# Two-layer relational graph convolution with edge messages, normalisation and root product

A Trainium2 kernel in raw Bass, and a series of changes to it. Each change is traced through the code, then its result is given.

Edges are cut into tiles of `T` = 127, and groups of up to four tiles are run through both layers; the printed assertions admit only `NC` = 49 node chunks and `NG` = 99 groups. GpSimd gathers source rows into `hb`, ScalarE normalises them in layer 0 and forms messages in `mt`, VectorE builds masks and the same-node matrices `sm`, and TensorE computes products into `ps_y` and node sums into `ps_o`. ScalarE copies products to `yb`, puts the carry from the previous group into its row 0, and copies the sums to `ob`, from which they are scattered into a DRAM accumulator. After each layer's edges, a loop over node chunks adds the root product; in layer 1 some chunks (`OWN_FIRST`) have that product computed ahead and parked in free SBUF until `add_held` adds it. Every engine has its own stream, and counting semaphores such as `o_ps`, `y_ps`, `own_ps` and `held_added` order them.

## The inputs

The reference program's inputs, by name, type and shape:

~~~text
x: float32 [50000, 128]
src: int32 [50000]
dst: int32 [50000]
edge_attr_128: float32 [50000, 128]
edge_type_8: int32 [50000]
L0_gnn_weight: float32 [2, 8, 128, 128]
L0_gnn_root: float32 [2, 128, 128]
L0_gnn_bias: float32 [2, 128]
L0_gnn_bn_gamma: float32 [2, 128]
L0_gnn_bn_beta: float32 [2, 128]
~~~

## The kernel

This version passes the check below. Parts that the changes do not touch are left out, as marked.

~~~python
import math
import concourse.bass as bass
from concourse import mybir
from contextlib import ExitStack
P = 128
FP32 = mybir.dt.float32
I32 = mybir.dt.int32
U32 = mybir.dt.uint32
BF16 = mybir.dt.bfloat16
ALU = mybir.AluOpType
ACT = mybir.ActivationFunctionType
BN_EPS = 1e-5
LN_EPS = 1e-5
def wait(eng, sem, value):
    if value > 0:
        eng.wait_ge(sem, value)
class Chain:
    def __init__(self, eng, sem):
        self.eng, self.sem, self.count = eng, sem, 0
    def mark(self, instruction):
        instruction.then_inc(self.sem, 1)
        self.count += 1
    def join(self):
        self.eng.wait_ge(self.sem, self.count)
    def link(self, instruction):
        self.mark(instruction)
        self.join()
def gnn_kernel(nc, x, src, dst, edge_attr, edge_type, weight, root, bias, gamma, beta, out):
    N, D = x.shape
    E = src.shape[0]
    L, R = weight.shape[0], weight.shape[1]
    assert D == P and edge_attr.shape == (E, D) and L == 2
    CW = 8
    F = -(-N // (P * CW)) * CW
    FE = F
    NC = F // CW
    PV = N - (P - 1) * F
    CR = P * CW
    LASTP = (N - (NC - 1) * CR) // CW
    assert E == N and 0 < PV < F and N == (NC - 1) * CR + LASTP * CW and 96 < LASTP < P
    NROWS = P * (F + 2)
    PADDST = P * (F + 1)
    KEYS = (R + 1) * NROWS
    BIG = float(1 << 22)
    SPARE_ROW = P * F
    T = P - 1
    H = 4
    W4 = H * D
    NT = -(-E // T)
    NTP = -(-NT // P) * P
    NB = NTP // P
    NG = -(-NT // H)
    FULLB = NT // P
    assert NB == FULLB + 1 and T * (P * FULLB) + T < E
    REST = NT - FULLB * P
    ENDW = E - (T * (NT - 1) - 1)
    HB, XB, SM, OB = 20, 4, 3, 4
    LEAD, LAST_LEAD = (20, 9), 7
    SLOTS = 4
    AHEAD = 2
    RING = (HB, 9)
    HELD = [6 * i + 6 for i in range(8)]
    OWN_FIRST = sorted([0, 1, *range(4, 37, 2), 27, 31, 37])
    ZW = 14 * D
    ZN = F * D // ZW
    CZ = -(-((KEYS + P) // P) // ZW)
    KEPT = 38
    EARLY = [c for c in range(NC) if c not in HELD]
    NE = 2 * len(EARLY)
    ES = 7
    RI = 2 * SLOTS
    ROWS = [[c for c in range(NC) if c not in (HELD, OWN_FIRST)[l]] for l in range(2)]
    NR = [len(ROWS[l]) for l in range(2)]
    def own_half(g):
        k = (g - 6) // 2
        return k if g >= 6 and g % 2 == 0 and k < 2 * len(OWN_FIRST) else None
    assert 6 + 2 * 2 * len(OWN_FIRST) <= NG
    WITH_HALF = sorted(list(range(3, NG - 1, 2)) + list(range(26, 26 + 2 * (NE - 48), 2)))
    assert len(WITH_HALF) == NE and WITH_HALF[-1] < NG - 1
    def early_half(g):
        return WITH_HALF.index(g) if g in WITH_HALF else None
    ARENA = KEPT * CW * D
    def tiles(g):
        return [s * NG + g for s in range(H) if s * NG + g < NT]
    ORDER = [(g, t) for g in range(NG) for t in tiles(g)]
    assert sorted(t for g, t in ORDER) == list(range(NT)) and tiles(0) == [s * NG for s in range(H)]
    def sums_done(l, g):
        return l * NT + sum(len(tiles(k)) for k in range(g + 1))
    ctx = ExitStack()
    with ctx:
        def sb(name, shape, dt=FP32):
            return ctx.enter_context(nc.sbuf_tensor(name, shape, dt))
        def sem(name):
            return ctx.enter_context(nc.semaphore(name))
        def dram(name, shape):
            return nc.dram_tensor(name, shape, FP32, kind="Internal").ap()
        h1_tab = dram("h1_rows", [P * F, D])
        hn_tab = dram("hn_rows", [P * F, D])
        acc = [dram(f"acc_{l}", [P * F + NTP * P, D]) for l in range(L)]
        inv_tab = dram("inv_rows", [P * F + 1, 1])
        key_count = dram("key_count", [KEYS + P, 1])
        spill = dram("spill", [P, (NC - KEPT) * CW * D])
        arena = sb("arena", [P, ARENA])
        chunk_mem = sb("chunk_mem", [P, 2 * SLOTS * CW * D])
        used = {"arena": 0, "chunk": 0}
        def part(which, mem, shape, dt=FP32):
            n = math.prod(shape[1:])
            flat = mem[:, used[which]:used[which] + n]
            used[which] += n
            if dt != FP32:
                flat = flat.bitcast(dt)
            if len(shape) == 3:
                flat = flat.rearrange("p (a b) -> p a b", a=shape[1])
            if len(shape) == 4:
                flat = flat.rearrange("p (a b c) -> p a b c", a=shape[1], b=shape[2])
            return flat
        def early(shape, dt=FP32):
            return part("arena", arena, shape, dt)
        def setup(shape, dt=FP32):
            return part("chunk", chunk_mem, shape, dt)
# ... lines 121 to 132 left out
        J = H - 1
# ... lines 134 to 169 left out
        MK = 3
        MKS = (MK, MK - 1)
# ... lines 172 to 174 left out
        def before_mk(shape, dt=FP32):
            return part("mk", mk_mem, shape, dt)
# ... lines 177 to 195 left out
        MT = 4
# ... lines 197 to 202 left out
        flags_from = used["arena"]
        sm = early([P, SM, W4])
        yb = early([P, 2, H, D])
        ob = early([P, OB, H, D])
        hb_from = used["arena"]
# ... lines 208 to 216 left out
        mv = sb("mv", [P, CW, 2])
        ve = sb("ve", [P, CW])
        sd = sb("sd", [P, CW])
        rstd = sb("rstd", [P, 2, CW])
        nmr = sb("nmr", [P, 2, CW])
        xc = chunk_mem[:, 0:SLOTS * CW * D].rearrange("p (s c d) -> p s c d", s=SLOTS, d=D)
        ac = chunk_mem[:, SLOTS * CW * D:2 * SLOTS * CW * D].rearrange("p (s c d) -> p s c d", s=SLOTS, d=D)
        ht = sb("ht", [P, 2, CW * D])
        spare = sb("spare", [P, 2, CW * D])
        eh = spare[:, :, :].rearrange("p a (b c d) -> p (a b) c d", b=2, d=D)
        def eh_at(k):
            s = k % ES
            return eh[:, s, :, :] if s < SLOTS else eh_more[:, s - SLOTS, :, :]
        bstat = sb("bstat", [P, NC * 2, 6])
        bmv = sb("bmv", [P, 2])
        bsd = sb("bsd", [P, 1])
        bsq = sb("bsq", [P, 1])
        brs = sb("brs", [P, 1])
        mean_b = sb("mean_b", [P, 1])
        dev_b = sb("dev_b", [P, 1])
        kept = arena[:, 0:KEPT * CW * D].rearrange("p (k n) -> p k n", k=KEPT)
        assert used["arena"] <= ARENA and used["chunk"] <= 2 * SLOTS * CW * D, used
        def words(a):
            return arena[:, a:a + CW * D]
        ZFREE = 2 * R * D + W4 + 2 * D
        assert ZFREE + CW * D == mk_from and 11 * CW * D >= mk_from + MKS[1] * (R - 1) * W4
        assert 14 * CW * D <= mk_from + MKS[0] * (R - 1) * W4 and hb_from + RING[1] * W4 <= 31 * CW * D and R * D == CW * D
        own_place = {0: words(0), 1: words(ZFREE)}
        own_place.update({c: kept[:, k, :] for c, k in zip((6, 8, 10), (11, 12, 13))})
        own_place.update({c: ac[:, s, :, :].rearrange("p c d -> p (c d)") for s, c in enumerate((4, 12, 14, 16))})
        own_place.update({c: xc[:, s, :, :].rearrange("p c d -> p (c d)") for s, c in enumerate((18, 20, 22, 24))})
        own_place.update({c: kept[:, 31 + k, :] for k, c in enumerate((26, 28, 30, 32, 34, 36, 37))})
        own_place.update({27: spare[:, 0, :], 31: spare[:, 1, :]})
        assert sorted(own_place) == OWN_FIRST
        STOOD = {2: 1, 11: 6, 13: 10, 33: 30, 35: 34}
        def own_at(i):
            return own_place[OWN_FIRST[i]]
        XLATE = ROWS[1].index(25)
        YLATE = 19
        YI = 6
        y_from = hb_from - YI * CW * D
        assert XLATE % SLOTS == 0 and y_from >= YLATE * CW * D and hb_from >= 25 * CW * D
        HELD_SLOTS = [k for k in range(NG - HB, NG) if k % HB % 2 == 0 and k % HB + 1 < HB][:len(HELD)]
        assert len(HELD_SLOTS) == len(HELD)
        def place(l, c):
            return ROWS[l].index(c) % SLOTS
        def late(c):
            return ROWS[1].index(c) >= XLATE
        def rows_at(l, c):
            if l == 0 and c in HELD:
                k = HELD_SLOTS[HELD.index(c)] % HB
                return hb[:, k:k + 2, :, :].rearrange("p s c d -> p (s c) d")
            if l == 1 and not late(c):
                k = 2 * place(1, c)
                return hb[:, k:k + 2, :, :].rearrange("p s c d -> p (s c) d")
            return xc[:, place(l, c), :, :]
        SPILLED = NC - KEPT - 2 - 2 - SLOTS
        assert SPILLED > 0 and SPILLED + 2 <= KEPT
        def acc_at(l, c):
            if l == 1:
                if c < YLATE:
                    return words(y_from + c % YI * CW * D).rearrange("p (c d) -> p c d", d=D)
                return ac[:, (c - YLATE) % SLOTS, :, :]
            s = c % RI
            if s < SLOTS:
                return ac[:, s, :, :]
            return mk_mem[:, (s - SLOTS) * CW * D:(s - SLOTS + 1) * CW * D].rearrange("p (c d) -> p c d", d=D)
        def flat_chunk(mem, s):
            return mem[:, s, :, :].rearrange("p c d -> p (c d)")
        def sums_at(c):
            k = c - KEPT
            if k < 0:
                return kept[:, c, :]
            if k < SPILLED + 2:
                return spare[:, k % 2, :]
            if c < NC - SLOTS:
                return flat_chunk(xc, place(1, c + 2))
            return flat_chunk(ac, (c - YLATE) % SLOTS)
        def spilled(c):
            return 0 <= c - KEPT < SPILLED
        def sums_last(c):
            return kept[:, c - KEPT, :] if spilled(c) else sums_at(c)
        XS = SLOTS + 1
        def x_last(c):
            if c >= SLOTS + SPILLED:
                return sums_last(c - SLOTS).rearrange("p (c d) -> p c d", d=D)
            s = c % SLOTS
            if s < 2:
                return xc[:, place(1, NC - 2 + s), :, :]
            return ht[:, s - 2, :].rearrange("p (c d) -> p c d", d=D)
        assert SPILLED <= SLOTS
        def pb(name):
            return ctx.enter_context(nc.psum_tensor(name, [P, W4], FP32))
        ps_t = [pb("ps_t0"), pb("ps_t1")]
        ps_y = [pb("ps_y0"), pb("ps_y1")]
        ps_o = [pb("ps_o0"), pb("ps_o1")]
        ps_s = [pb("ps_s0"), pb("ps_s1")]
        ps_turn, ps_type = ps_t[0], ps_s
        def own_banks(c):
            return (ps_o, ps_y)[c % 2]
        def sum_banks(c):
            return (ps_s, ps_y, ps_o)[c % 3]
        def owns_done(c):
            return 2 * sum(1 for k in OWN_FIRST if k <= c)
        def keeps_done(c):
            return 2 * sum(1 for k in ROWS[1] if k <= c)
        pool_own = sem("pool_own")
        dve_own = sem("dve_own")
# ... lines 325 to 371 left out
        yb_ready = sem("yb_ready")
        o_ps = sem("o_ps")
        carried = sem("carried")
        join_set = sem("join_set")
# ... lines 376 to 388 left out
        ac_in = [sem(f"ac_in{s}") for s in range(RI)]
        held_added = sem("held_added")
        eh_in = [sem(f"eh_in{s}") for s in range(ES)]
        eh_out = [sem(f"eh_out{s}") for s in range(ES)]
# ... lines 393 to 419 left out
        def row_parts(c):
            return ((0, P),) if c < NC - 1 else ((0, 96), (96, LASTP))
        def row_dma(eng, tile, a, c, semaphore, load):
            n = row_parts(c)[-1][1]
            far = bass.AP(a.tensor, c * CR * D, [[CW * D, n], [1, CW * D]]).rearrange("p (c d) -> p c d", d=D)
            for lo, hi in row_parts(c):
                o, i = (tile[lo:hi], far[lo:hi]) if load else (far[lo:hi], tile[lo:hi])
                eng.dma_start(o, i).then_inc(semaphore, 16)
        def table_dma(eng, tile, a, c, semaphore, load):
            far = bass.AP(a.tensor, c * CR * D, [[CW * D, P], [1, CW * D]])
            near = tile.rearrange("p c d -> p (c d)")
            o, i = (near, far) if load else (far, near)
            eng.dma_start(o, i).then_inc(semaphore, 16)
        def half_rows(k):
            return EARLY[k // 2] * CR + (k % 2) * H
        def rows_of(g):
            return len(tiles(g)) if early_half(g) is None else 2 * H
        def late_chunks(c):
            return sum(1 for k in range(c) if k not in EARLY)
        def rows_count(l, c):
            before = ROWS[0] if l == 1 else ROWS[0][:ROWS[0].index(c) + 1]
            n = sum(16 if k in EARLY else 16 * len(row_parts(k)) for k in before if place(0, k) == place(l, c))
            return n if l == 0 else n + 16 * (ROWS[1].index(c) // SLOTS + 1)
        def turned_count(l, c):
            if l == 0:
                return c + 1
            return NC + sum(1 for k in ROWS[1] if k <= c)
        def slot_uses(gg, ring):
            return gg // ring + 1
        def hb_slot(gg):
            return gg % NG % RING[gg // NG]
        def got_count(gg):
            return 16 * sum(len(tiles(k % NG)) for k in range(gg + 1) if hb_slot(k) == hb_slot(gg))
        def tiles_done(gg, ring):
            return sum(len(tiles(k % NG)) for k in range(gg % ring, gg + 1, ring))
        def out_count(c):
            s = c % SLOTS
            return 16 * (len(range(s, NC, RI)) + sum(len(row_parts(k)) for k in range(s, c + 1, SLOTS)))
        def y_in(c):
            return ac_in[c % YI] if c < YLATE else late_in[(c - YLATE) % SLOTS]
        def y_count(c):
            if c >= YLATE:
                return 16 * (len(range((c - YLATE) % SLOTS, NE, ES)) + (c - YLATE) // SLOTS + 1)
            return 16 * (len(range(c % YI, NC, RI)) + c // YI + 1)
        def all_stored(eng):
            for s in range(RI):
                eng.wait_ge(rows_out[s], 16 * len(range(s, NC, RI)))
        def xb_parts(g):
            ts = tiles(g)
            w = len(ts)
            if g == 0:
                return [(1, 113, 0, 1, 0), (113, P, 0, 1, 112), (0, P, 1, w - 1, T * ts[1] - 1)]
            if ts[-1] == NT - 1:
                return [(0, P, 0, w - 1, T * g - 1), (0, ENDW, w - 1, 1, T * (NT - 1) - 1)]
            return [(0, P, 0, w, T * g - 1)]
        def xb_count(gg):
            return 16 * sum(len(xb_parts(k % NG)) for k in range(gg % XB, gg + 1, XB))
        @block.sync
        def _(sp):
            def tile_rows(near, far, landed):
# ... lines 480 to 486 left out
                sp.dma_start(near[REST - 1:REST, FULLB, 0:ENDW],
                             bass.AP(far.tensor, T * (NT - 1) - 1, [[P, 1], [1, ENDW]])).then_inc(landed, 16)
            sp.wait_ge(blank, 1)
            tile_rows(tm_src, src, src_in)
# ... lines 491 to 500 left out
            def edge_rows(g, l):
                gg = l * NG + g
                wait(sp, t_ready, gg - XB + 1)
                for lo, hi, j, w, e in xb_parts(g):
                    far = bass.AP(edge_attr.tensor, e * D, [[D, hi - lo], [T * NG * D, w], [1, D]])
                    sp.dma_start(xb[lo:hi, gg % XB, j:j + w, :], far).then_inc(xb_in[gg % XB], 16)
# ... lines 507 to 514 left out
            def half_out(k):
                sp.wait_ge(eh_ready, k + 1)
                sp.dma_start(bass.AP(hn_tab.tensor, half_rows(k) * D, [[CW * D, P], [1, H * D]]),
                             eh_at(k).rearrange("p c d -> p (c d)")).then_inc(eh_out[k % ES], 16)
            for l in range(L):
# ... lines 520 to 544 left out
                def node_rows(k):
# ... lines 546 to 549 left out
                    elif l == 1 and XLATE <= k < XLATE + SLOTS:
                        sp.wait_ge(held_added, owns_done((18, 20, 22, 24)[k - XLATE]))
                    elif k >= SLOTS:
                        sp.wait_ge(hT_ps, turned_count(l, ROWS[l][k - SLOTS]))
                    table_dma(sp, rows_at(l, c), (hn_tab, h1_tab)[l], c, xc_in[s], True)
                if l == 0:
# ... lines 556 to 558 left out
                    for s in range(ES):
                        sp.wait_ge(eh_out[s], 16 * len(range(s, NE, ES)))
                for k in range(SLOTS):
                    node_rows(k)
                sp.wait_ge(joined, 16 * (l + 1))
                for c in range(NC):
# ... lines 565 to 571 left out
                    else:
                        if YI <= c < YLATE:
                            sp.wait_ge(sT_ps, NC + c - YI + 1)
                        elif YLATE <= c < YLATE + SLOTS:
                            sp.wait_ge(held_added, owns_done((4, 12, 14, 16)[c - YLATE]))
                        elif c >= YLATE + SLOTS:
                            sp.wait_ge(sT_ps, NC + c - SLOTS + 1)
# ... lines 579 to 599 left out
        def _(pool):
# ... lines 601 to 612 left out
            def at(ap):
                return bass.IndirectOffsetOnAxis(ap=ap, axis=0)
            def gather(g, t, l):
                gg = l * NG + g
                if t == g:
                    if g >= RING[l]:
                        pool.wait_ge(tr_ps, gg - RING[l] + 1)
                pool.indirect_dma_start(out=hb[:, hb_slot(gg), t // NG, :], out_offset=None, in_=(x, h1_tab)[l],
                                        in_offset=at(src_t[:, t:t + 1])).then_inc(got[hb_slot(gg)], 16)
# ... lines 622 to 630 left out
            def scatter_alone(g, t, l):
                gg = l * NG + g
                j = t // NG
                if j > 0:
                    pool.wait_ge(scat_out[gg % OB], 16 * (tiles_done(gg, OB) - len(tiles(g)) + j))
                elif gg > 0:
                    pool.wait_ge(scat_out[(gg - 1) % OB], 16 * tiles_done(gg - 1, OB))
                scatter(g, t, l, True)
            def gathers_before(n, l):
                first, least = LEAD[l] * H, LAST_LEAD * H
                return min(NT, first + n * (NT - first) // (NT - least))
            def join_streams(l):
                for s in range(OB):
                    last = max(k for k in range((l + 1) * NG) if k % OB == s)
                    pool.wait_ge(scat_out[s], 16 * tiles_done(last, OB))
                pool.wait_ge(join_at_ready, 1)
                pool.wait_ge(join_ready, l + 1)
                pool.indirect_dma_start(out=acc[l], out_offset=at(join_at[:, 0:1]), in_=join_sum[:, :], in_offset=None,
                                        bounds_check=N - 1, oob_is_err=False, compute_op=ALU.add).then_inc(joined, 16)
# ... lines 650 to 684 left out
        def _(dve):
# ... lines 686 to 755 left out
            def scan(to, same, add, initial, way):
                return v.tensor_tensor_scan(to[:, way], same[:, way], add[:, way], initial, ALU.mult, ALU.add)
# ... lines 758 to 805 left out
                def over_equal(col, weights, how, val, n):
                    dve.wait_ge(keyb_ps, n + 1)
                    slow.link(v.tensor_scalar(same_key[:, :], ps_t[n % 2][:, 0:D], col, None, ALU.is_equal))
                    dve.sem_inc(keyb_read, 1)
                    slow.link(v.tensor_tensor_reduce(out=junk[:, :], in0=same_key[:, :], in1=weights[:, :], scale=1.0, scalar=0.0,
                                                     op0=ALU.mult, op1=how, accum_out=val))
# ... lines 812 to 832 left out
            def counts_in():
                dve.wait_ge(inv_ps, 1)
                own.link(v.tensor_copy(inv_t[:, :], ps_t[1][:, :]))
                own.link(v.memset(inv_t[0:1, :], 1.0))
# ... lines 837 to 841 left out
            def flat(ap):
                return ap.rearrange("p c d -> p (c d)")
# ... lines 844 to 859 left out
            def group_scales(g):
                w = rows_of(g)
                wait(dve, h_ready, g - 1)
                dve.wait_ge(sd_ready, g + 1)
                own.link(v.reciprocal(rstd[:, g % 2, 0:w], sd[:, 0:w]))
                v.scalar_tensor_tensor(nmr[:, g % 2, 0:w], mv[:, 0:w, 0], -1.0, rstd[:, g % 2, 0:w],
                                       ALU.mult, ALU.mult).then_inc(rs_ready, 1)
# ... lines 867 to 892 left out
            def same_node(g, l):
                gg = l * NG + g
                if gg >= SM:
                    k = gg - SM
                    dve.wait_ge(o_ps, sums_done(k // NG, k % NG))
                for t in tiles(g):
                    c = slice(t // NG * D, (t // NG + 1) * D)
# ... lines 900 to 912 left out
            def join_rows():
                dve.wait_ge(join_to_ps, 1)
                v.tensor_copy(join_at[:, :], ps_t[1][0:J, 0:1]).then_inc(join_at_ready, 1)
            for l in range(L):
# ... lines 917 to 933 left out
                def row_stats(c):
                    dve.wait_ge(held_in, 16 * sum(len(row_parts(k)) for k in HELD))
                    for j in range(CW):
                        own.mark(v.bn_stats(st6[:, j, :], rows_at(0, c)[:, j, :]))
                    own.join()
                    for j in range(CW):
                        own.mark(v.bn_aggr(mv[:, j, :], st6[:, j, :]))
                    own.join()
                    v.tensor_scalar(ve[:, :], mv[:, :, 1], LN_EPS, None, ALU.add).then_inc(nve_ready, 1)
                def row_scales(c):
                    u = late_chunks(c)
                    wait(dve, nh_ready, u - 1)
                    dve.wait_ge(nsd_ready, u + 1)
                    own.link(v.reciprocal(rstd[:, u % 2, :], sd[:, :]))
                    v.scalar_tensor_tensor(nmr[:, u % 2, :], mv[:, :, 0], -1.0, rstd[:, u % 2, :], ALU.mult, ALU.mult).then_inc(nrs_ready, 1)
                def add_own(c):
                    dve.wait_ge(ac_in[c % RI], 16 * (c // RI + 1))
                    for q in range(2):
                        rows = flat(acc_at(0, c)[:, q * H:q * H + H, :])
                        dve.wait_ge(own_ps, 2 * c + q + 1)
                        v.tensor_tensor(rows, rows, own_banks(c)[q][:, :], ALU.add).then_inc(sum_ready, 1)
                def add_held(c):
                    i = OWN_FIRST.index(c)
                    dve.wait_ge(first_ready, 2 * i + 2)
                    dve.wait_ge(sT_ps, NC + c + 1)
                    for q in range(2):
                        cols_ = slice(q * W4, (q + 1) * W4)
                        v.tensor_tensor(sums_at(c)[:, cols_], sum_banks(c)[q][:, :], own_at(i)[:, cols_], ALU.add).then_inc(held_added, 1)
                def features(c):
                    n = row_parts(c)[-1][1]
                    for q in range(2):
# ... lines 965 to 967 left out
                        else:
                            if c in OWN_FIRST:
                                dve.wait_ge(held_added, owns_done(c) - 1 + q)
                            else:
                                dve.wait_ge(keep_ready, keeps_done(c) - 1 + q)
# ... lines 973 to 985 left out
                else:
                    for c in range(NC + 1):
                        if c in OWN_FIRST:
                            add_held(c)
                        if c >= 1:
# ... lines 991 to 1002 left out
                if l == 0:
                    dve.wait_ge(bnb_ps, 1)
                    own.link(v.tensor_copy(bn_b[:, :, :].rearrange("p k d -> p (k d)"), ps_o[0][:, 0:2 * D]))
                    dve.sem_inc(bnb_ready, 1)
            for c in range(NC):
                dve.wait_ge(x_in[c % XS], 16 * sum(len(row_parts(k)) for k in range(c % XS, c + 1, XS)))
                for q in range(2):
                    dve.wait_ge(fT_ps, 2 * c + q + 1)
# ... lines 1011 to 1013 left out
        def _(act):
# ... lines 1015 to 1034 left out
            def root_of(g):
                w = rows_of(g)
                act.wait_ge(ve_ready, g + 1)
                a_.activation(sd[:, 0:w], ve[:, 0:w], ACT.Sqrt).then_inc(sd_ready, 1)
            def normalised(g):
                act.wait_ge(rs_ready, g + 1)
                k = early_half(g)
                if k is not None:
# ... lines 1043 to 1046 left out
                    ins.then_inc(eh_ready, 1)
                for j in range(len(tiles(g))):
                    row = hb[:, hb_slot(g), j, :]
                    ins = a_.activation(row, row, ACT.Relu, scale=rstd[:, g % 2, j:j + 1], bias=nmr[:, g % 2, j:j + 1])
                ins.then_inc(h_ready, 1)
            def message(g, l):
                gg = l * NG + g
                n = len(tiles(g)) * D
                act.wait_ge(tr_ps, gg + 1)
                wait(act, y_ps, gg - MT + 1)
                a_.activation(mt[:, gg % MT, 0:n], ps_turn[:, 0:n], ACT.Relu).then_inc(m_ready, 1)
            def products_out(g, l):
                gg = l * NG + g
                w = len(tiles(g))
                act.wait_ge(y_ps, gg + 1)
                if gg >= 2:
                    act.wait_ge(o_ps, sums_done((gg - 2) // NG, (gg - 2) % NG))
                a_.activation(yb[:, gg % 2, 0:w, :].rearrange("p w d -> p (w d)"), ps_y[gg % 2][:, 0:w * D],
                              ACT.Copy).then_inc(yb_ready, 1)
            def carry(g, l):
                gg = l * NG + g
                w = len(tiles(g))
                act.wait_ge(yb_ready, gg + 1)
                to = yb[0:1, gg % 2, 0:w, :].rearrange("p w d -> p (w d)")
                if g == 0:
                    a_.activation(to, zeros[0:1, 0:w * D], ACT.Copy).then_inc(carried, 1)
                else:
                    act.wait_ge(o_ps, sums_done(l, g - 1))
                    a_.activation(to, ps_o[(gg - 1) % 2][0:1, 0:w * D], ACT.Copy).then_inc(carried, 1)
            def sums_out(g, l):
                gg = l * NG + g
                w = len(tiles(g))
                act.wait_ge(o_ps, sums_done(l, g))
                if gg >= OB:
                    act.wait_ge(scat_out[gg % OB], 16 * tiles_done(gg - OB, OB))
                a_.activation(ob[:, gg % OB, 0:w, :].rearrange("p w d -> p (w d)"), ps_o[gg % 2][:, 0:w * D],
                              ACT.Copy).then_inc(ob_ready, 1)
            def first_turned(k):
                act.wait_ge(ownT_ps, k + 1)
                if k >= 2:
                    act.wait_ge(first_ps, k - 1)
                a_.activation(ht[:, k % 2, 0:W4], ps_t[1][:, :], ACT.Relu, scale=bn_col[:, 0, 0:1],
                              bias=bn_col[:, 0, 1:2]).then_inc(ownT_ready, 1)
            def first_out(k):
                act.wait_ge(first_ps, k + 1)
                a_.activation(own_at(k // 2)[:, k % 2 * W4:(k % 2 + 1) * W4], ps_t[1][:, :], ACT.Copy).then_inc(first_ready, 1)
            for l in range(L):
# ... lines 1094 to 1109 left out
                        first_out(own_half(i - 2))
                act.wait_ge(join_ps, l + 1)
                wait(act, joined, 16 * l)
                a_.activation(join_sum[:, :], ps_y[0][0:J, 0:D], ACT.Copy).then_inc(join_ready, 1)
                def own_rows(c, l=l):
                    u = turned_count(l, c) - 1
                    for q in range(2):
                        act.wait_ge(hT_ps, u + 1)
                        wait(act, own_ps, 2 * (u - 2) + q + 1)
                        part_ = ht[:, u % 2, q * W4:(q + 1) * W4]
                        if l == 0:
                            ins = a_.activation(part_, ps_t[q][:, :], ACT.Copy)
                        else:
                            ins = a_.activation(part_, ps_t[q][:, :], ACT.Relu, scale=bn_col[:, 0, 0:1], bias=bn_col[:, 0, 1:2])
                        ins.then_inc(hT_ready, 1)
                def rows_scaled(c):
                    u = late_chunks(c)
                    act.wait_ge(nrs_ready, u + 1)
                    for j in range(CW):
                        row = rows_at(0, c)[:, j, :]
                        ins = a_.activation(row, row, ACT.Relu, scale=rstd[:, u % 2, j:j + 1], bias=nmr[:, u % 2, j:j + 1])
                    ins.then_inc(nh_ready, 1)
                def store_sums(c):
                    act.wait_ge(sum_ready, 2 * c + 2)
                    table_dma(act, acc_at(0, c), h1_tab, c, rows_out[c % RI], False)
                def keep_sums(c):
                    u = turned_count(1, c) - 1
                    if c in STOOD:
                        act.wait_ge(held_added, owns_done(STOOD[c]))
                    for q in range(2):
                        act.wait_ge(own_ps, 2 * u + q + 1)
                        k = c - KEPT
                        if 2 <= k < SPILLED + 2:
                            act.wait_ge(spill_out[k % 2], 16 * (k // 2))
                            act.wait_ge(stat_read, 2 * NC + 2 * (c - 2) + q + 1)
                        a_.activation(sums_at(c)[:, q * W4:(q + 1) * W4], sum_banks(c)[q][:, :], ACT.Copy).then_inc(keep_ready, 1)
                    if spilled(c):
                        act.wait_ge(keep_ready, keeps_done(c))
                        act.dma_start(spill[:, k * CW * D:(k + 1) * CW * D], sums_at(c)).then_inc(spill_out[k % 2], 16)
                if l == 0:
                    for c in range(-3, NC + 2):
                        if 0 <= c < NC:
                            own_rows(c)
                        if 0 <= c - 2 < NC:
                            store_sums(c - 2)
                        if c + 2 in HELD:
                            rows_scaled(c + 2)
                        if c + 3 in HELD:
                            act.wait_ge(nve_ready, late_chunks(c + 3) + 1)
                            a_.activation(sd[:, :], ve[:, :], ACT.Sqrt).then_inc(nsd_ready, 1)
                else:
                    for c in range(NC + 2):
                        if c in ROWS[1]:
                            own_rows(c)
                        if c - 2 in ROWS[1]:
                            keep_sums(c - 2)
# ... lines 1166 to 1181 left out
        def _(pe):
            te = nc.tensor
            def on_all(to, col):
                return te.matmul(to, col.to_broadcast([P, P]), ident[:, :], start=True, stop=True)
            def cols(bank, of):
                for b in range(NB):
                    last = te.transpose(bank[:, b * P:(b + 1) * P], of[:, b, 0:P], ident[:, :])
                return last
            pe.wait_ge(consts, 6)
# ... lines 1191 to 1194 left out
            pe.wait_ge(falls_ready, 1)
            te.matmul(ps_s[0][:, 0:1], ones[:, :], falls[:, :], start=True, stop=True).then_inc(flag_ps, 1)
            pe.wait_ge(cols_ready, 3)
            cols(ps_o[0], slot)
            cols(ps_y[0], kill)
            cols(ps_o[1], agree).then_inc(cols_ps, 1)
            pe.wait_ge(tails_ready, 1)
            for w in range(2):
                te.matmul(ps_y[1][0:R, w * P:(w + 1) * P], tails[:, w, :], ident[:, :], start=True, stop=True)
                last = te.matmul(ps_y[1][0:R, (2 + w) * P:(3 + w) * P], through[:, w:w + 1].to_broadcast([P, R]), ident[:, :],
                                 start=True, stop=True)
            last.then_inc(rows_ps, 1)
            pe.wait_ge(carries_ready, 1)
            for w in range(2):
                last = te.matmul(ps_s[1][:, w * R:(w + 1) * R], row_carry[:, w, w:w + P], ident[0:R, 0:R], start=True, stop=True)
            last.then_inc(carries_ps, 1)
            for r in range(R):
                pe.wait_ge(both_ready, r + 1)
                last = te.matmul(ps_o[1][:, 0:FE], ident[:, :], both[r], start=r == 0, stop=r == R - 1)
            last.then_inc(total_ps, 1)
            pe.wait_ge(flag_ready, 1)
# ... lines 1216 to 1226 left out
            def turn(g, l):
                gg = l * NG + g
                pe.wait_ge(t_ready, gg + 1)
                wait(pe, m_ready, gg)
                for j in range(len(tiles(g))):
                    last = te.transpose(ps_turn[:, j * D:(j + 1) * D], hb[:, hb_slot(gg), j, :], ident[:, :])
                last.then_inc(tr_ps, 1)
            def spread(bank, g):
                for t in tiles(g):
                    j = t // NG
                    last = te.matmul(bank[:, j * D:(j + 1) * D], ident_b[:, t % P:t % P + 1].to_broadcast([P, P]),
                                     rows_b[:, t // P, :], start=True, stop=True)
                return last
            def types(g, l):
                gg = l * NG + g
                wait(pe, mk_ready, gg - 1)
                spread(ps_type[gg % 2], g).then_inc(types_ps, 1)
            def products(g, j, l):
                gg = l * NG + g
                if j >= len(tiles(g)):
                    return
                c = slice(j * D, (j + 1) * D)
                if j == 0:
                    pe.wait_ge(mk_ready, gg + 1)
                    wait(pe, yb_ready, gg - 1)
                for r in range(R - 1):
                    te.matmul(ps_y[gg % 2][:, c], mk[:, gg % MKS[l], r, c], w_sb[l][:, r * D:(r + 1) * D], start=r == 0, stop=False)
                last = te.matmul(ps_y[gg % 2][:, c], mt[:, gg % MT, c], w_sb[l][:, (R - 1) * D:R * D], start=False, stop=True)
                if j == len(tiles(g)) - 1:
                    last.then_inc(y_ps, 1)
            def node_sums(g, l):
                gg = l * NG + g
                pe.wait_ge(s_ready, gg + 1)
                pe.wait_ge(carried, gg + 1)
                wait(pe, ob_ready, gg - 1)
                for j in range(len(tiles(g))):
                    c = slice(j * D, (j + 1) * D)
                    te.matmul(ps_o[gg % 2][:, c], sm[:, gg % SM, c], yb[:, gg % 2, j, :], start=True, stop=True).then_inc(o_ps, 1)
            def first_rows(k):
                i = k // 2
                pe.wait_ge(own_in[i % 2], 16 * (i // 2 + 1))
                wait(pe, first_ready, k)
                for j in range(H):
                    a = (k % 2 * H + j) * D
                    last = te.transpose(ps_t[1][:, j * D:(j + 1) * D], own_at(i)[:, a:a + D], ident[:, :])
                last.then_inc(ownT_ps, 1)
            def first_product(k):
                pe.wait_ge(ownT_ready, k + 1)
                te.matmul(ps_t[1][:, :], root_sb[:, D:2 * D], ht[:, k % 2, 0:W4], start=True, stop=True).then_inc(first_ps, 1)
            for l in range(L):
                for i in range(-2, NG + 1):
                    if l == 0 and i == 0:
                        pe.wait_ge(tminv_in, 32)
                        cols(ps_t[1], tm_inv).then_inc(inv_ps, 1)
                    for j in range(H):
                        if l == 1 and j == 2 and own_half(i) is not None:
                            first_rows(own_half(i))
                        if l == 1 and j == 2 and i >= 1 and own_half(i - 1) is not None:
                            first_product(own_half(i - 1))
                        if 0 <= i < NG:
                            products(i, j, l)
                        if j == 1 and 0 <= i + 2 < NG:
                            types(i + 2, l)
                            turn(i + 2, l)
                    if i >= 1:
                        node_sums(i - 1, l)
                    if l == 0 and i == 10:
                        pe.wait_ge(join_set, 1)
                        te.matmul(ps_t[1][0:J, 0:1], join_to[:, :], ones[0:1, 0:1], start=True, stop=True).then_inc(join_to_ps, 1)
                pe.wait_ge(ob_ready, (l + 1) * NG)
                for s in range(J):
                    last = te.matmul(ps_y[0][0:J, 0:D], join_mix[:, s, :], ob[0:1, (l * NG + NG - 1) % OB, s, :],
                                     start=s == 0, stop=s == J - 1)
                last.then_inc(join_ps, 1)
                def rows_turned(c, l=l):
                    if l == 0 and c not in EARLY:
                        pe.wait_ge(nh_ready, late_chunks(c) + 1)
                    else:
                        pe.wait_ge(xc_in[place(l, c)], rows_count(l, c))
                    wait(pe, hT_ready, 2 * (turned_count(l, c) - 1))
                    for j in range(CW):
                        last = te.transpose(ps_t[j // H][:, (j % H) * D:(j % H + 1) * D], rows_at(l, c)[:, j, :], ident[:, :])
                    last.then_inc(hT_ps, 1)
                def own_product(c):
                    for q in range(2):
                        pe.wait_ge(hT_ready, 2 * c + q + 1)
                        wait(pe, sum_ready, 2 * (c - 2) + q + 1)
                        for j in range(H):
                            k = (q * H + j) * D
                            last = te.matmul(own_banks(c)[q][:, j * D:(j + 1) * D], ht[:, c % 2, k:k + D], root_sb[:, 0:D],
                                             start=True, stop=True)
                        last.then_inc(own_ps, 1)
                def sums_turned(c, l=l):
# ... lines 1320 to 1322 left out
                    else:
# ... lines 1324 to 1326 left out
                        elif c == 1:
                            pe.wait_ge(join_ready, 2)
                        elif c - 3 in OWN_FIRST:
                            pe.wait_ge(held_added, owns_done(c - 3))
                        elif c >= 3:
                            pe.wait_ge(keep_ready, keeps_done(c - 3))
                    to = ps_s if l == 0 else sum_banks(c)
                    alone = l == 0 or c in OWN_FIRST
                    for j in range(CW):
                        last = te.matmul(to[j // H][:, (j % H) * D:(j % H + 1) * D], acc_at(l, c)[:, j, :], ident[:, :],
                                         is_transpose=True, start=alone or j % H == 0, stop=alone)
                    last.then_inc(sT_ps, 1)
                def product_added(c):
                    u = turned_count(1, c) - 1
                    for q in range(2):
                        pe.wait_ge(hT_ready, 2 * u + q + 1)
                        for j in range(H):
                            k = (q * H + j) * D
                            last = te.matmul(sum_banks(c)[q][:, j * D:(j + 1) * D], root_sb[:, D:2 * D], ht[:, u % 2, k:k + D],
                                             start=False, stop=j == H - 1)
                        last.then_inc(own_ps, 1)
# ... lines 1348 to 1363 left out
                if l == 0:
                    pe.wait_ge(bn_ready, 1)
                    for k in range(2):
                        last = on_all(ps_o[0][:, k * D:(k + 1) * D], bn_col[:, 0, k:k + 1])
                    last.then_inc(bnb_ps, 1)
                    pe.wait_ge(bnb_ready, 1)
            for c in range(NC):
                sums = sums_last(c)
                for q in range(2):
                    pe.wait_ge(aff_ready, 2 * c + q + 1)
                    wait(pe, f_ready, 2 * (c - 1) + q + 1)
                    for j in range(H):
                        a = (q * H + j) * D
                        last = te.transpose(ps_t[q][:, j * D:(j + 1) * D], sums[:, a:a + D], ident[:, :])
                    last.then_inc(fT_ps, 1)
_INS = ['x', 'src', 'dst', 'edge_attr_128', 'edge_type_8', 'L0_gnn_weight', 'L0_gnn_root', 'L0_gnn_bias',
        'L0_gnn_bn_gamma', 'L0_gnn_bn_beta']
def kernel(**inputs):
# ... lines 1382 to 1387 left out
    for name in _INS:
        a = _np.ascontiguousarray(inputs[name])
        arrays[f"in_{name}_dram"] = a
        args.append(nc.dram_tensor(f"in_{name}_dram", a.shape, _mybir.dt.from_np(a.dtype), kind="ExternalInput").ap())
    out = nc.dram_tensor("out_0_dram", inputs["x"].shape, _mybir.dt.float32, kind="ExternalOutput").ap()
# ... lines 1393 to 1396 left out
~~~

## The check

Each version is built for the chip and then run in the instruction-level simulator with its race detector on. The run must end, and the outputs must be finite and agree with the reference within bounds. A version can fail by a data race (a PSUM bank conflict among them), a semaphore race, a deadlock, NaN or inf, wrong values, a read of memory that it has not written, or a refusal by the build. The simulator fills memory that was never written with NaN and refuses most reads of bytes that still belong to an earlier tile.

## Change 1, to the kernel above

~~~diff
--- before.py
+++ after.py
@@ -85,7 +85,7 @@
     ORDER = [(g, t) for g in range(NG) for t in tiles(g)]
     assert sorted(t for g, t in ORDER) == list(range(NT)) and tiles(0) == [s * NG for s in range(H)]
     def sums_done(l, g):
-        return l * NT + sum(len(tiles(k)) for k in range(g + 1))
+        return l * NG + g + 1
     ctx = ExitStack()
     with ctx:
         def sb(name, shape, dt=FP32):
~~~

The change makes `sums_done` return a count of groups and leaves the `o_ps` increment on each matmul of `node_sums`. Two things are to be checked: whether `o_ps` at `sums_done(l, g)` implies that every matmul of group `g` into `ps_o` has finished before `carry` and `sums_out` read it, and whether `products_out` and `same_node` rewrite `yb` and `sm` only after `node_sums` has read them.

Group 0 has four tiles, because `tiles(0) == [s * NG for s in range(H)]` and `H = 4`. `node_sums(0, 0)` issues four matmuls into `ps_o[0]`, each with `.then_inc(o_ps, 1)`, so the group is complete at 4. `sums_done(0, 0)` now returns 1. `sums_out(0, 0)` waits only by `act.wait_ge(o_ps, sums_done(l, g))`, since its `scat_out` wait begins at `gg >= OB`. ScalarE may therefore read all 512 columns after the first matmul, while TensorE still writes slices `j` = 1 to 3. The 512 fp32 columns are one 2 KiB bank, and the Trainium skill's PSUM page calls two engines on one bank and quadrant a collision, whichever bytes they touch. `carry(1, 0)` reads the same bank behind the same count.

`products_out` also waits for `y_ps` at `gg + 1`. TensorE issues `products` of `gg` at least one iteration after `node_sums` of `gg - 2`, and matmuls complete in program order, so `yb` is safe. `same_node(3, 0)` waits for 1 where four matmuls read `sm[:, 0]`. That second shortfall concerns group 3; group 0's own read of `ps_o[0]` breaks first.

Verdict: it fails with a data race.

Result: the version failed with a data race.

~~~text
PsumBankConflict: PSUM bank conflict (core 0): Activation READ(ps_o0) and the earlier PE WRITE(ps_o0) both use PSUM bank 4, partitions 0-31, and nothing orders them: the earlier instruction is PE instruction #139 and engine Activation is only synchronized with PE instructions through #136. Two engines may not access one 2048-byte PSUM bank within the same 32-partition quadrant at the same time, reads included and whether or not their bytes overlap (here partitions 0-127 on PE and 0-127 on Activation): the bank is one single-ported RAM per partition and the hardware does not arbitrate. On trn2 the NEFF runs to completion and NRT reports TRAINIUM_NC_ERROR_TYPE_PSUM_COLLISION (NRT_EXEC_COMPLETED_WITH_ERR, code 1004), a colliding read can return corrupted data and a colliding Activation or DVE write is mostly dropped; measured for every pairing of a PE write, an Activation read or write and a DVE read or write in one block, clean across quadrants and across banks. Order the two with a semaphore wait, or put them on different banks. (neuron-cc's scheduler fences such pairs, in a pass concourse does not run; Tile serializes the accesses to each PSUM bank.)
[cut]
~~~

## Change 2, to the kernel above

~~~diff
--- before.py
+++ after.py
@@ -60,7 +60,7 @@
     AHEAD = 2
     RING = (HB, 9)
     HELD = [6 * i + 6 for i in range(8)]
-    OWN_FIRST = sorted([0, 1, *range(4, 37, 2), 27, 31, 37])
+    OWN_FIRST = sorted([*range(0, 37, 2), 27, 31, 37])
     ZW = 14 * D
     ZN = F * D // ZW
     CZ = -(-((KEYS + P) // P) // ZW)
@@ -241,14 +241,13 @@
         ZFREE = 2 * R * D + W4 + 2 * D
         assert ZFREE + CW * D == mk_from and 11 * CW * D >= mk_from + MKS[1] * (R - 1) * W4
         assert 14 * CW * D <= mk_from + MKS[0] * (R - 1) * W4 and hb_from + RING[1] * W4 <= 31 * CW * D and R * D == CW * D
-        own_place = {0: words(0), 1: words(ZFREE)}
+        own_place = {0: words(0), 2: words(ZFREE)}
         own_place.update({c: kept[:, k, :] for c, k in zip((6, 8, 10), (11, 12, 13))})
         own_place.update({c: ac[:, s, :, :].rearrange("p c d -> p (c d)") for s, c in enumerate((4, 12, 14, 16))})
         own_place.update({c: xc[:, s, :, :].rearrange("p c d -> p (c d)") for s, c in enumerate((18, 20, 22, 24))})
         own_place.update({c: kept[:, 31 + k, :] for k, c in enumerate((26, 28, 30, 32, 34, 36, 37))})
         own_place.update({27: spare[:, 0, :], 31: spare[:, 1, :]})
         assert sorted(own_place) == OWN_FIRST
-        STOOD = {2: 1, 11: 6, 13: 10, 33: 30, 35: 34}
         def own_at(i):
             return own_place[OWN_FIRST[i]]
         XLATE = ROWS[1].index(25)
@@ -1134,8 +1133,6 @@
                     table_dma(act, acc_at(0, c), h1_tab, c, rows_out[c % RI], False)
                 def keep_sums(c):
                     u = turned_count(1, c) - 1
-                    if c in STOOD:
-                        act.wait_ge(held_added, owns_done(STOOD[c]))
                     for q in range(2):
                         act.wait_ge(own_ps, 2 * u + q + 1)
                         k = c - KEPT
~~~

The change puts chunk 2 in `OWN_FIRST` in place of chunk 1, gives it `words(ZFREE)`, and removes `STOOD` with its wait in `keep_sums`. Two things are to be checked: whether `keep_sums(3)` writes `kept[:, 3, :]` only after `add_held(2)` has read `words(ZFREE)`, and whether `keep_sums` of 11, 13, 33 and 35 writes only after `add_held` of 6, 10, 30 and 34 has read there.

`R * D == CW * D` gives `R` = 8, so `ZFREE` is 16D + 4D + 2D = 22D, and `words(ZFREE)` covers 22D to 30D of `arena`. `kept[:, 3, :]` is 24D to 32D. `keep_sums(3)` now waits only for `own_ps`, and the wait in `sums_turned(3)` names `owns_done(0)`, chunk 0. `add_held(2)` is not covered by these.

For 11, 13 and 33, `product_added` follows `sums_turned` calls whose `held_added` waits name chunks 6 (at 9), 10 and 30. At 35 that wait names 32, while the deleted line named 34.

An earlier break lies inside `add_held(2)`. Its target `sums_at(2)` is 16D to 24D. At `q` = 0 it reads 22D to 26D and writes 16D to 20D; at `q` = 1 it writes 20D to 24D. The second write covers 22D to 24D, which the first add reads. VectorE issues both in order, but issue is not completion, and no wait stands between: `q` = 0 raises `held_added` and VectorE does not wait for it. `sT_ps` of chunk 2 releases this pair before `product_added(3)` lets `keep_sums(3)` write, so in TensorE's order this race comes first.

Verdict: it fails with a data race.

Result: the version failed with a data race.

~~~text
RaceCondition: Single-core race (core 0)
WRITE(arena) without proper synchronization with prior op READ(arena) which is DVE instruction #4805, but this WRITE is only synchronized with DVE instructions through #4802.
Prior Instruction I-28038 : DVE TensorTensor wait:S[sT_ps]>=52 out=[dt.float32@arena_set+2048:[[38912, 128], [1, 512]]] in=[dt.float32@ps_o0_set:[[512, 128], [1, 512]], dt.float32@arena_set+2816:[[38912, 128], [1, 512]]] op=AluOpType.add  update:S[held_added]++1
Current Instruction I-28039 : DVE TensorTensor out=[dt.float32@arena_set+2560:[[38912, 128], [1, 512]]] in=[dt.float32@ps_o1_set:[[512, 128], [1, 512]], dt.float32@arena_set+3328:[[38912, 128], [1, 512]]] op=AluOpType.add  update:S[held_added]++1
~~~

## Change 3, to the kernel above

This one passes the check and is taken as given; later changes start from it.

~~~diff
--- before.py
+++ after.py
@@ -75,7 +75,7 @@
         k = (g - 6) // 2
         return k if g >= 6 and g % 2 == 0 and k < 2 * len(OWN_FIRST) else None
     assert 6 + 2 * 2 * len(OWN_FIRST) <= NG
-    WITH_HALF = sorted(list(range(3, NG - 1, 2)) + list(range(26, 26 + 2 * (NE - 48), 2)))
+    WITH_HALF = sorted(list(range(9, NG - 1, 2)) + list(range(22, 22 + 2 * (NE - 45), 2)))
     assert len(WITH_HALF) == NE and WITH_HALF[-1] < NG - 1
     def early_half(g):
         return WITH_HALF.index(g) if g in WITH_HALF else None
~~~

## Change 4, on top of change 3

~~~diff
--- before.py
+++ after.py
@@ -85,7 +85,7 @@
     ORDER = [(g, t) for g in range(NG) for t in tiles(g)]
     assert sorted(t for g, t in ORDER) == list(range(NT)) and tiles(0) == [s * NG for s in range(H)]
     def sums_done(l, g):
-        return l * NT + sum(len(tiles(k)) for k in range(g + 1))
+        return l * NG + g + 1
     ctx = ExitStack()
     with ctx:
         def sb(name, shape, dt=FP32):
@@ -1261,7 +1261,8 @@
                 wait(pe, ob_ready, gg - 1)
                 for j in range(len(tiles(g))):
                     c = slice(j * D, (j + 1) * D)
-                    te.matmul(ps_o[gg % 2][:, c], sm[:, gg % SM, c], yb[:, gg % 2, j, :], start=True, stop=True).then_inc(o_ps, 1)
+                    last = te.matmul(ps_o[gg % 2][:, c], sm[:, gg % SM, c], yb[:, gg % 2, j, :], start=True, stop=True)
+                last.then_inc(o_ps, 1)
             def first_rows(k):
                 i = k // 2
                 pe.wait_ge(own_in[i % 2], 16 * (i // 2 + 1))
~~~

The change moves the `o_ps` increment to the last matmul of each group in `node_sums` and makes `sums_done` count groups. Two things are to be checked: whether every wait on `o_ps` takes its value from `sums_done` and counts groups in both layers, and whether that single increment implies that all of the group's matmuls have written `ps_o` and read `sm` and `yb`.

`products_out`, `carry`, `sums_out` and `same_node` all wait on `o_ps` through `sums_done`. It returns `l * NG + g + 1`, which is `gg + 1`: 1 for the first group, 99 for the last of layer 0, 100 for the first of layer 1. `node_sums` runs once per group in rising `gg` and now adds 1, so `o_ps` stands at `gg + 1` when group `gg` ends. `same_node` passes `k = gg - SM`, and `products_out` passes `gg - 2`; both split into `// NG` and `% NG`, giving `k + 1` and `gg - 1`. No printed wait mixes tiles with groups.

`last` is the final matmul of the loop over `tiles(g)`, which holds at least one tile. The Trainium skill's TensorE page states that matmuls start and complete in program order and that one increment on the last is sound. When it fires, every slice of `ps_o[gg % 2]` that the group uses is written, and each matmul has consumed its `sm` and `yb` operands. The same matmul formerly brought `o_ps` to the count of all tiles through that group, and `node_sums` keeps its place and its three waits, so each waiter is released by the same instruction as in the version it starts from. No new circle of waits arises.

Verdict: it passes the check.

Result: the version passed the check.
